# A change to a kernel

A Trainium2 kernel in raw Bass. Each change is traced through the code before it is run; then its result is given, and at the end why.

## The inputs

From the reference program:

~~~python
kernel_name = 'mk_cond_seq_d2_seqx_r2_caf0f7'
~~~

The reference program's inputs, by name, type and shape:

~~~text
x: float32 [16, 512, 512]
cond_2048: float32 [16, 1024]
mask_BxS_ff1: float32 [16, 512]
mask_BxSx1_fk1: float32 [16, 512, 1]
L0_cond_norm_w: float32 [512]
L0_cond_norm_b: float32 [512]
L0_cond_q_w: float32 [512, 512]
L0_cond_q_b: float32 [512]
L0_cond_k_w: float32 [512, 512]
L0_cond_k_b: float32 [512]
L0_cond_v_w: float32 [512, 512]
L0_cond_v_b: float32 [512]
L0_cond_emb_w: float32 [1024, 1024]
L0_cond_emb_b: float32 [1024]
L0_cond_sb_norm_w: float32 [512]
L0_cond_sb_norm_b: float32 [512]
L0_cond_out_w: float32 [512, 512]
L0_cond_out_b: float32 [512]
L1_cond_ln_w: float32 [512]
L1_cond_ln_b: float32 [512]
L1_cond_Wq: float32 [512, 512]
L1_cond_bq: float32 [512]
L1_cond_Wk: float32 [512, 512]
L1_cond_bk: float32 [512]
L1_cond_Wv: float32 [512, 512]
L1_cond_bv: float32 [512]
L1_cond_W_emb: float32 [1024, 1024]
L1_cond_b_emb: float32 [1024]
L1_cond_ln2_w: float32 [512]
L1_cond_ln2_b: float32 [512]
L1_cond_W_out: float32 [512, 512]
L1_cond_b_out: float32 [512]
~~~

## The kernel

This version passes the check below. Parts that the changes do not touch are left out, as marked.

~~~python
from contextlib import ExitStack
import concourse.bass as bass
from concourse import mybir
F32 = mybir.dt.float32
F32R = mybir.dt.float32r
ALU = mybir.AluOpType
ACT = mybir.ActivationFunctionType
AXX = mybir.AxisListType.X
P = 128
T = 512
D = 512
TT = T // P
KT = D // P
DH0 = 32
HG = P // DH0
NG = KT
SLOTS = TT * HG
LAG = 3
H0 = NG * HG
DH1 = 64
H1 = D // DH1
TE = 1024
CT = TE // P
EPS = 1e-5
BIG = 1000000.0
DMA = 16
ROWS_MAX = 98
ROWS_EXP = 100
B_ROWS = 2 * (TE // P + 2 * KT) + 3 * KT
def by_head(features):
    return features.rearrange("p (j m) -> p m j", j=HG)
def as_by_head(features):
    return features.rearrange("p (m j) -> p m j", j=HG)
def high_of_weight(act, raw, row_scale, hi, hi_done, src=lambda w: w, dst=lambda w: w):
    for kt in range(KT):
        if row_scale is None:
            act.activation(dst(hi[:, kt, :]), src(raw[:, kt, :]), ACT.Copy).then_inc(hi_done, 1)
        else:
            act.activation(dst(hi[:, kt, :]), src(raw[:, kt, :]), ACT.Copy, scale=row_scale[:, kt:kt + 1]
                           ).then_inc(hi_done, 1)
def low_of_weight(dve, raw, row_scale, hi, lo, hi_done, lo_done, src=lambda w: w, dst=lambda w: w):
    for kt in range(KT):
        dve.wait_ge(hi_done, kt + 1)
        high = dst(hi[:, kt, :].bitcast(F32))
        if row_scale is None:
            last = dve.tensor_tensor(dst(lo[:, kt, :]), src(raw[:, kt, :]), high, ALU.subtract)
        else:
            last = dve.scalar_tensor_tensor(out=dst(lo[:, kt, :]), in0=src(raw[:, kt, :]),
                                            scalar=row_scale[:, kt:kt + 1], in1=high,
                                            op0=ALU.mult, op1=ALU.subtract)
    last.then_inc(lo_done, 1)
class Shared:
    def __init__(self, nc, ctx, B):
        def sb(name, shape):
            return ctx.enter_context(nc.sbuf_tensor(name, shape, F32))
        self.ident = sb("ident", [P, P])
        self.film_a = [sb(f"film_a{i}", [P, KT, B]) for i in range(2)]
        self.film_b = [sb(f"film_b{i}", [P, KT, B]) for i in range(2)]
        self.mask1_col = sb("mask1_col", [P, TT, B])
        self.cols = sb("b_cols", [P, B_ROWS])
        self.eb = [self.cols[:, 16 * i:16 * i + 8] for i in range(2)]
        self.n2w = [self.cols[:, 16 * i + 8:16 * i + 12] for i in range(2)]
        self.n2b = [self.cols[:, 16 * i + 12:16 * i + 16] for i in range(2)]
        self.lnw, self.lnb, self.k_b = (self.cols[:, 32 + 4 * i:36 + 4 * i] for i in range(3))
def attention_phase(nc, shared, x, mask, mask1, norm_w, norm_b, q_w, q_b, k_w, k_b, v_w, v_b, cond, films, b_vectors,
                    yT_dram, sums_dram, mb_dram, mb1_dram):
    B = x.shape[0]
    with ExitStack() as ctx:
        def sb(name, shape, dt=F32):
            return ctx.enter_context(nc.sbuf_tensor(name, shape, dt))
        def bank(name):
            return ctx.enter_context(nc.psum_tensor(name, [P, 512], F32))
        def sem(name):
            return ctx.enter_context(nc.semaphore(name))
        w_hi = {n: sb(f"w{n}_hi", [P, KT, D], F32R) for n in "qkv"}
        w_lo = {n: sb(f"w{n}_lo", [P, KT, D], F32R) for n in "qkv"}
        q_stack = sb("q_stack", [P, NG, HG, T], F32R)
        k_stack = sb("k_stack", [P, NG, HG, T], F32R)
        probs = sb("probs", [P, TT, HG, T])
        probs_sum = sb("probs_sum", [P, HG, T])
        xT_hi = sb("xT_hi", [P, KT, T], F32R)
        xT_lo = sb("xT_lo", [P, KT, T], F32R)
        v_sb = sb("v_sb", [P, TT, D])
        x_sb = sb("x_sb", [P, TT, D])
        stage = {n: sb(f"{n}_stage", [P, 2, T], F32R) for n in "qk"}
        y_stage = sb("y_stage", [P, 2, T])
        sums_stage = sb("sums_stage", [P, T])
        negmax = sb("negmax", [P, SLOTS])
        shift = sb("shift", [SLOTS, 2, P], F32R)
        ident = shared.ident
        head_sel = sb("head_sel", [P, NG, DH0])
        small_rows = sb("small_rows", [2 * KT, P])
        small_cols = sb("small_cols", [P, 2 * KT])
        nw, nb = (small_cols[:, KT * i:KT * (i + 1)] for i in range(2))
        bias_cols = sb("bias_cols", [P, 2, NG])
        bias = {n: bias_cols[:, i, :] for i, n in enumerate("qk")}
        v_bias = sb("v_bias", [P, D])
        mask_col = sb("mask_col", [P, TT, B])
        raw_bias = probs_sum[:, 0:2, :]
        full_bias = probs_sum[:, 2:4, :]
        emb = [[part.rearrange("p c n -> p (c n)").rearrange("p (c n) -> p c n", c=2)
                for part in (x_sb[:, :, :], probs[:, 0, :, :], probs[:, 1, :, :], last)]
               for last in (v_sb[:, :, :], probs[:, 2, :, :])]
        cond_rows = v_sb[0:B, 0:2, :].rearrange("p a n -> p (a n)")
        b_rows = v_sb[0:B_ROWS, 2, 0:P]
        ones = y_stage[0:2, 0, :]
        condT = sb("condT", [P, CT, DH0])
        row_sel = sb("row_sel", [P, B])
        film_rows = raw_bias
        film_c = sb("film_c", [P, 2, KT, B])
        w_raw = {n: probs[:, i, :, :] for i, n in enumerate("qkv")}
        mb_full = probs[0:B, 3, 0, :]
        mb1_full = y_stage[0:B, 1, :]
        mask_full = sums_stage[0:B, :]
        mb = probs[0:B, 3, 1:3, :]
        nb_rep = probs[:, 3, 3, :].rearrange("p (k c) -> p k c", k=KT)
        stats = sb("stats", [P, TT, 6])
        mv = sb("mv", [P, TT, 2])
        var_eps = sb("var_eps", [P, TT])
        rstd = sb("rstd", [P, TT])
        minus_half = sb("minus_half", [P, TT])
        max_bank = [bank(f"max_bank{i}") for i in range(2)]
        exp_bank = [bank(f"exp_bank{i}") for i in range(2)]
        y_bank = bank("y_bank")
        sums_bank = bank("sums_bank")
        work_bank = [bank(f"work_bank{i}") for i in range(2)]
        ident_zero, ident_done = sem("ident_zero"), sem("ident_done")
        norm_in, bias_in, mask_in = sem("norm_in"), sem("bias_in"), sem("mask_in")
        cond_in, b_rows_in, emb_in = sem("cond_in"), sem("b_rows_in"), sem("emb_in")
        cond_act, cond_turned, condT_done = sem("cond_act"), sem("cond_turned"), sem("condT_done")
        film_full, film_copied, row_sel_done = sem("film_full"), sem("film_copied"), sem("row_sel_done")
        film_made, film_step = sem("film_made"), sem("film_step")
        ones_set, ones_in, head_sel_zero = sem("ones_set"), sem("ones_in"), sem("head_sel_zero")
        w_in = {n: sem(f"w{n}_in") for n in "qkv"}
        cols_made, cols_done = sem("cols_made"), sem("cols_done")
        nb_rep_done = sem("nb_rep_done")
        w_hi_done, w_split = {n: sem(f"w{n}_hi_done") for n in "qkv"}, sem("w_split")
        bias_made, bias_full, v_bias_done = sem("bias_made"), sem("bias_full"), sem("v_bias_done")
        bias_turned, bias_done = sem("bias_turned"), sem("bias_done")
        mb_step, mb_stored = sem("mb_step"), sem("mb_stored")
        x_in, ln_stats = sem("x_in"), sem("ln_stats")
        rstd_done, xhat_done = sem("rstd_done"), sem("xhat_done")
        work_full, work_read = sem("work_full"), sem("work_read")
        hi_done = sem("hi_done")
        stack_in = [sem(f"stack_in{g}") for g in range(NG)]
        shift_hi, shift_in = sem("shift_hi"), [sem(f"shift_in{g}") for g in range(NG)]
        max_full, max_done = sem("max_full"), sem("max_done")
        exp_full, exp_done = sem("exp_full"), sem("exp_done")
        probs_added, pv_done = sem("probs_added"), sem("pv_done")
        v_done, v_added = sem("v_done"), sem("v_added")
        y_read, y_stored = sem("y_read"), [sem(f"y_stored{i}") for i in range(2)]
        sums_full, sums_read, sums_stored = sem("sums_full"), sem("sums_read"), sem("sums_stored")
        def projections(g, last):
            early, late = (8, 9, 10, 11), (13, 14, 15, 15)
            pair = [("q", "q", (g + 2) % NG, (0, 1, 2, 3)), ("k", "k", (g + 2) % NG, (4, 5, 6, 7))]
            if g == 0:
                return pair + [("v2", "v", 2, early), ("v3", "v", 3, late)]
            if g == 1:
                return pair
            if last:
                return []
            if g == 2:
                return pair + [("q1", "q", 1, late)]
            return [("k", "k", 1, (0, 1, 2, 3)), ("v0", "v", 0, (5, 7, 8, 9)), ("v1", "v", 1, late)]
        X_TURNS = (8, 10, 11, 13)
        MAX_TURN = 12
        def uses_of(g, last):
            at = [(slots[0], name) for name, _, _, slots in projections(g, last)]
            if g == 1 and not last:
                at += [(k, f"x{tt}") for tt, k in enumerate(X_TURNS)]
            if not last or g < NG - 1:
                at += [(MAX_TURN, "m")]
            return [name for _, name in sorted(at)]
        FIRST_USES = [f"x{tt}" for tt in range(TT)] + ["q0", "k0", "q1", "k1", "m", "v0", "v1"]
        USES = sum(len(uses_of(g, False)) for g in range(NG))
        assert USES % 2 == 0
        def maxima(k):
            return range(min(k * 3 // 2, SLOTS), min((k + 1) * 3 // 2, SLOTS))
        def exp_of(b, g, k):
            if k >= LAG:
                return b, g, k - LAG
            return (b, g - 1, k - LAG + SLOTS) if g else (b - 1, NG - 1, k - LAG + SLOTS)
        def use(b, g, what, last=False):
            n = len(FIRST_USES) + sum(len(uses_of(h, last)) for h in range(g)) + uses_of(g, last).index(what)
            return n, b * USES + n
        def step_of(b, g):
            return b * NG + g
        STACK_DMAS = 2 * 3 + 1
        order = {n: dict(src=by_head, dst=as_by_head) if n in "qk" else {} for n in "qkv"}
        def add_probs(eng, s, mt, first=False):
            eng.wait_ge(exp_done, SLOTS * s + HG * (mt + 1))
            if mt == 1:
                if not first:
                    eng.wait_ge(sums_full, s)
                so_far = probs[:, 0, :, :]
            else:
                eng.wait_ge(probs_added, (TT - 1) * s + mt - 1)
                so_far = probs_sum[:, :, :]
            eng.tensor_tensor(probs_sum[:, :, :], so_far, probs[:, mt, :, :], ALU.add
                               ).then_inc(probs_added, 1)
        block = ctx.enter_context(nc.Block())
        @block.sync
        def _(sp):
            sp.dma_start(x_sb[:, :, :], x[0].rearrange("(t p) d -> p t d", p=P)).then_inc(x_in, DMA)
            for i, src in enumerate((norm_w, norm_b)):
                sp.dma_start(small_rows[KT * i:KT * (i + 1), :], src.rearrange("(t p) -> t p", p=P)
                             ).then_inc(norm_in, DMA)
            def load_weight(n, w):
                sp.dma_start(w_raw[n], w.rearrange("(t p) n -> p t n", p=P)).then_inc(w_in[n], DMA)
            def load_emb(i, part):
                sp.dma_start(emb[i][part], films[i][part * 2 * P:(part + 1) * 2 * P, :]
                             .rearrange("(c p) n -> p c n", p=P)).then_inc(emb_in, DMA)
            load_weight("q", q_w)
            sp.dma_start(mask_full, mask).then_inc(mask_in, DMA)
            sp.dma_start(mb1_full, mask1).then_inc(mask_in, DMA)
            load_weight("k", k_w)
            sp.dma_start(cond_rows, cond).then_inc(cond_in, DMA)
            for dst, src in ((raw_bias[:, 0, :], q_b), (raw_bias[:, 1, :], k_b), (v_bias[:, :], v_b)):
                sp.dma_start(dst, src.partition_broadcast(P)).then_inc(bias_in, DMA)
            load_weight("v", v_w)
            at = 0
            for v in b_vectors:
                n = v.shape[0] // P
                sp.dma_start(b_rows[at:at + n, :], v.rearrange("(t p) -> t p", p=P)).then_inc(b_rows_in, DMA)
                at += n
            sp.wait_ge(mb_step, 6)
            sp.dma_start(mb_dram, mb).then_inc(mb_stored, DMA)
            sp.dma_start(mb1_dram, mb1_full).then_inc(mb_stored, DMA)
            sp.wait_ge(mb_stored, 2 * DMA)
            def mask_rows(b, g):
                sp.dma_start(k_stack[96:98, g, :, :].bitcast(F32),
                             mb_dram[b].unsqueeze(1).broadcast_to([2, HG, T])).then_inc(stack_in[g], DMA)
            def stack(n, g):
                parts = {"q": (0, 1, 0), "k": (0, 0, 1)}[n]
                dst = {"q": q_stack, "k": k_stack}[n]
                for row, part in enumerate(parts):
                    sp.dma_start(dst[DH0 * row:DH0 * row + DH0, g, :, :].bitcast(F32),
                                 stage[n][:, part, :].bitcast(F32)).then_inc(stack_in[g], DMA)
            def shift_rows(b, g, count):
                sp.wait_ge(work_read, count)
                for part in range(2):
                    sp.dma_start(q_stack[ROWS_MAX + part:ROWS_MAX + part + 1, g, :, :].bitcast(F32),
                                 shift[:, part, :].bitcast(F32)).then_inc(shift_in[g], DMA)
            sp.wait_ge(ones_set, 1)
            for rows in (q_stack[96:98, :, :, :], k_stack[98:100, :, :, :]):
                sp.dma_start(rows.bitcast(F32).rearrange("p g j t -> p (g j) t"),
                             ones.unsqueeze(1).broadcast_to([2, NG * HG, T])).then_inc(ones_in, DMA)
            mask_rows(0, 0)
            mask_rows(0, 1)
            sp.wait_ge(work_full, TT)
            load_emb(0, 0)
            for i in range(2):
                sp.wait_ge(w_split, i + 1)
                sp.wait_ge(bias_made, i + 1)
                load_emb(0, 1 + i)
            sp.wait_ge(cols_made, 3)
            load_emb(0, 3)
            for g in range(2):
                for i, n in enumerate("qk"):
                    sp.wait_ge(work_read, TT + 2 * g + i + 1)
                    stack(n, g)
            sp.wait_ge(film_full, 1)
            sp.wait_ge(w_split, 3)
            sp.wait_ge(bias_made, 3)
            for part in range(4):
                load_emb(1, part)
            shift_rows(0, 0, FIRST_USES.index("m") + 1)
            def step(b, g, last=False, first=False):
                def copied(name):
                    sp.wait_ge(work_read, use(b, g, name, last)[1] + 1)
                has_next = not last or g < NG - 2
                s_b, s_g = (b, g + 2) if g + 2 < NG else (b + 1, g + 2 - NG)
                if has_next:
                    if not (first and g + 2 < NG):
                        sp.wait_ge(exp_full, SLOTS * (step_of(b, g) - 1))
                    mask_rows(s_b, s_g)
                if g == 2 and not last:
                    sp.wait_ge(work_full, use(b, 1, f"x{TT - 1}")[1] + 1)
                    if not (type(b) is int and b + 2 >= B):
                        load_x(b + 2)
                if has_next and g < NG - 1:
                    copied("q")
                    stack("q", s_g)
                if not (first and g == 0):
                    store_y(b, g - 1) if g else store_y(b - 1, NG - 1)
                if has_next:
                    copied("k")
                    stack("k", s_g)
                if g == 0 and not first:
                    store_sums(b - 1)
                if not last or g < NG - 1:
                    n_b, n_g = (b, g + 1) if g + 1 < NG else (b + 1, 0)
                    shift_rows(n_b, n_g, use(b, g, "m", last)[1] + 1)
                if g == 2 and not last:
                    sp.wait_ge(exp_full, SLOTS * step_of(b, g))
                    copied("q1")
                    stack("q", 1)
            def load_x(b):
                sp.dma_start(x_sb[:, :, :], x[b].rearrange("(t p) d -> p t d", p=P)).then_inc(x_in, DMA)
            def store_y(b, g):
                sp.wait_ge(y_read, step_of(b, g) + 1)
                sp.dma_start(yT_dram[b].rearrange("(j g l) t -> g j l t", j=HG, g=NG)[g], y_stage[:, g % 2, :]).then_inc(y_stored[g % 2], DMA)
            def store_sums(b):
                sp.wait_ge(sums_read, b + 1)
                for j in range(HG):
                    sp.dma_start(sums_dram[b][NG * j:NG * j + NG, :], sums_stage[DH0 * j:DH0 * j + NG, :]
                                 ).then_inc(sums_stored, DMA)
            sp.wait_ge(film_full, 2)
            load_x(1)
            for g in range(NG):
                step(0, g, first=True)
            with sp.Fori(1, B - 2) as b:
                for g in range(NG):
                    step(b, g)
            for g in range(NG):
                step(B - 2, g)
            for g in range(NG):
                step(B - 1, g, last=True)
            store_y(B - 1, NG - 1)
            store_sums(B - 1)
            for i in range(2):
                sp.wait_ge(y_stored[i], DMA * B * NG // 2)
            sp.wait_ge(sums_stored, DMA * HG * B)
        @block.gpsimd
        def _(pool):
            pool.memset(minus_half[:, :], -0.5).then_inc(ident_zero, 1)
            pool.memset(ident[:, :], 0.0).then_inc(ident_zero, 1)
            pool.wait_ge(ident_zero, 2)
            pool.affine_select(out=ident[:, :], in_=ident[:, :], compare_op=ALU.not_equal, fill=1.0,
                               base=0, pattern=[[-1, P]], channel_multiplier=1).then_inc(ident_done, 1)
            def inverse_deviation(b):
                pool.wait_ge(ln_stats, 3 * (b + 1))
                if not (type(b) is int and b == 0):
                    pool.wait_ge(xhat_done, TT * b)
                pool.tensor_tensor(rstd[:, :], var_eps[:, :], minus_half[:, :], ALU.pow).then_inc(rstd_done, 1)
            def step(b, g, first=False, last=False):
                s = step_of(b, g)
                if last and g == NG - 1:
                    return
                add_probs(pool, s, 1, first)
                add_probs(pool, s, 2)
                if g == 0 and not last:
                    inverse_deviation(b + 1)
                add_probs(pool, s, 3)
            inverse_deviation(0)
            for g in range(NG):
                step(0, g, first=(g == 0))
            with pool.Fori(1, B - 1) as b:
                for g in range(NG):
                    step(b, g)
            for g in range(NG):
                step(B - 1, g, last=True)
        @block.tensor
        def _(pe):
            def three_passes(out, lhs, rhs):
                n = 0
                for kt in range(KT):
                    for a, c in ((0, 0), (0, 1), (1, 0)):
                        last = pe.matmul(out, lhs(a, kt), rhs(c, kt), start=(n == 0), stop=(n == 3 * KT - 1))
                        n += 1
                return last
            wq_parts = {n: (w_hi[n], w_lo[n]) for n in "qkv"}
            xT = (xT_hi, xT_lo)
            def take_bank(n):
                static, number = n
                if static >= 2:
                    pe.wait_ge(work_read, number - 1)
                return work_bank[static % 2][:, :]
            def project_quarter(what, g, out, kt, first, stop):
                for i, (a, c) in enumerate(((0, 0), (0, 1), (1, 0))):
                    if what in "qk":
                        lhs, rhs = wq_parts[what][a][:, kt, g * P:(g + 1) * P], xT[c][:, kt, :]
                    else:
                        lhs, rhs = xT[c][:, kt, g * P:(g + 1) * P], wq_parts["v"][a][:, kt, :]
                    last = pe.matmul(out, lhs, rhs, start=(first and i == 0), stop=(stop and i == 2))
                if stop:
                    last.then_inc(work_full, 1)
            def transpose_x(tt, number):
                out = take_bank(number)
                for kt in range(KT):
                    last = pe.transpose(out[:, kt * P:(kt + 1) * P], x_sb[:, tt, kt * P:(kt + 1) * P], ident[:, :])
                last.then_inc(work_full, 1)
            def max_scores(b, g, m, first=False):
                j, nt = m // TT, m % TT
                if m == 0:
                    pe.wait_ge(stack_in[g], DMA * STACK_DMAS * (b + 1))
                if not (first and m < 2):
                    pe.wait_ge(max_done, SLOTS * step_of(b, g) + m - 1)
                pe.matmul(max_bank[m % 2][:, :], q_stack[0:ROWS_MAX, g, j, nt * P:(nt + 1) * P],
                          k_stack[0:ROWS_MAX, g, j, :], start=True, stop=True).then_inc(max_full, 1)
            def transpose_max(b, g, number):
                out = take_bank(number)
                pe.wait_ge(max_done, SLOTS * (step_of(b, g) + 1))
                pe.transpose(out[0:SLOTS, 0:P], negmax[:, :], ident[:, :]).then_inc(work_full, 1)
            def exp_scores(b, g, k, first=False):
                mt, j = k // HG, k % HG
                if k == 0:
                    pe.wait_ge(shift_in[g], 2 * DMA * (b + 1))
                if not (first and k < 2):
                    pe.wait_ge(exp_done, SLOTS * step_of(b, g) + k - 1)
                pe.matmul(exp_bank[k % 2][:, :], k_stack[0:ROWS_EXP, g, j, mt * P:(mt + 1) * P],
                          q_stack[0:ROWS_EXP, g, j, :], start=True, stop=True).then_inc(exp_full, 1)
            def weigh_values(b, g, mt):
                s = step_of(b, g)
                pe.wait_ge(exp_done, SLOTS * s + HG * (mt + 1))
                pe.wait_ge(v_done, TT * b + mt + 1)
                if mt == 0 and not (type(s) is int and s == 0):
                    pe.wait_ge(y_read, s)
                for j in range(HG):
                    last = pe.matmul(y_bank[DH0 * j:DH0 * (j + 1), :],
                                     v_sb[:, mt, P * j + DH0 * g:P * j + DH0 * (g + 1)],
                                     probs[:, mt, j, :], start=(mt == 0), stop=(mt == TT - 1))
                last.then_inc(pv_done, 1)
            def sum_probs(b, g):
                s = step_of(b, g)
                pe.wait_ge(probs_added, (TT - 1) * (s + 1))
                if type(s) is int and s == 0:
                    pe.wait_ge(film_step, 2)
                if g == 0 and not (type(b) is int and b == 0):
                    pe.wait_ge(sums_read, b)
                for j in range(HG):
                    last = pe.matmul(sums_bank[DH0 * j:DH0 * (j + 1), :], head_sel[:, g, :],
                                     probs_sum[:, j, :], start=(g == 0), stop=(g == NG - 1))
                last.then_inc(sums_full, 1)
            def bias_product(n, out):
                pe.wait_ge(w_in[n], DMA)
                for kt in range(KT):
                    last = pe.matmul(out[:, :], nb_rep[:, kt, :], w_raw[n][:, kt, :], start=(kt == 0), stop=(kt == KT - 1))
                last.then_inc(bias_made, 1)
            def film_products(i):
                pe.wait_ge(emb_in, DMA * 4 * (i + 1))
                for half, out in enumerate((sums_bank, y_bank)):
                    for c in range(CT // HG):
                        for j in range(HG):
                            last = pe.matmul(out[DH0 * j:DH0 * (j + 1), :], condT[:, HG * c + j, :],
                                             emb[i][2 * c + j // 2][:, j % 2, half * D:(half + 1) * D], start=(c == 0), stop=(c == CT // HG - 1))
                last.then_inc(film_full, 1)
            def film_columns(i):
                pe.wait_ge(film_copied, 2 * (i + 1))
                for dt in range(TE // P):
                    last = pe.matmul((exp_bank[1], sums_bank)[i][:, dt * B:(dt + 1) * B],
                                     film_rows.rearrange("p h n -> p (h n)")[:, dt * P:(dt + 1) * P], row_sel[:, :],
                                     start=True, stop=True)
                last.then_inc(film_made, 1)
            pe.wait_ge(ident_done, 1)
            pe.wait_ge(norm_in, 2 * DMA)
            pe.transpose(max_bank[0][:, 0:2 * KT], small_rows[:, :], ident[0:2 * KT, 0:2 * KT]).then_inc(cols_made, 1)
            pe.wait_ge(mask_in, 2 * DMA)
            for i, m in enumerate((mask_full, mb1_full)):
                for tt in range(TT):
                    last = pe.transpose(max_bank[1][:, (i * TT + tt) * B:(i * TT + tt + 1) * B], m[:, tt * P:(tt + 1) * P],
                                        ident[0:B, 0:B])
            last.then_inc(cols_made, 1)
            pe.wait_ge(cond_act, 1)
            for ct in range(CT):
                last = pe.transpose(y_bank[:, ct * B:(ct + 1) * B], cond_rows[:, ct * P:(ct + 1) * P], ident[0:B, 0:B])
            last.then_inc(cond_turned, 1)
            for tt in range(TT):
                pe.wait_ge(xhat_done, tt + 1)
                transpose_x(tt, (tt, tt))
            def project(what, g, number):
                out = take_bank((number, number))
                for kt in range(KT):
                    project_quarter(what, g, out, kt, kt == 0, kt == KT - 1)
            pe.wait_ge(nb_rep_done, 1)
            for i, what in enumerate("qk"):
                bias_product(what, exp_bank[i])
                if i == 0:
                    pe.wait_ge(work_read, TT)
                pe.wait_ge(w_split, i + 1)
                project(what, 0, TT + i)
                pe.wait_ge(bias_full, i + 1)
                for g in range(NG):
                    last = pe.transpose(exp_bank[i][:, g * P:(g + 1) * P], full_bias[:, i, g * P:(g + 1) * P], ident[:, :])
                last.then_inc(bias_turned, 1)
            pe.wait_ge(cols_done, 1)
            pe.wait_ge(b_rows_in, DMA * len(b_vectors))
            pe.transpose(max_bank[0][:, 0:B_ROWS], b_rows, ident[0:B_ROWS, 0:B_ROWS]).then_inc(cols_made, 1)
            pe.wait_ge(condT_done, 1)
            project("q", 1, TT + 2)
            project("k", 1, TT + 3)
            film_products(0)
            pe.wait_ge(cols_done, 3)
            for m in range(SLOTS):
                max_scores(0, 0, m, first=True)
                if m == 2:
                    pe.wait_ge(film_copied, 2)
                    bias_product("v", y_bank)
                if m == 8:
                    pe.wait_ge(row_sel_done, 1)
                    pe.wait_ge(bias_done, 2)
                    film_columns(0)
            n = TT + 4
            transpose_max(0, 0, (n, n))
            pe.wait_ge(w_split, 3)
# ... lines 496 to 501 left out
            def exp_slot(b, g, e, first=False):
                exp_scores(b, g, e, first)
                before = (b, g - 1) if g else (b - 1, NG - 1)
                if e in (6, 10, 14):
                    weigh_values(b, g, (e - 6) // 4)
                if e == 2 and not first:
                    weigh_values(*before, TT - 1)
                if e == 7 and not first:
                    sum_probs(*before)
            def step(b, g, last=False, first=False):
                banks = {}
                has_next = not last or g < NG - 1
                n_b, n_g = (b, g + 1) if g + 1 < NG else (b + 1, 0)
                for k in range(SLOTS):
                    if not (first and g == 0 and k < LAG):
                        exp_slot(*exp_of(b, g, k), first and g == 0)
# ... lines 518 to 524 left out
                    for name, what, tile, slots in projections(g, last):
                        for kt in range(KT):
# ... lines 527 to 532 left out
                            project_quarter(what, tile, banks[name], kt, kt == 0, kt == KT - 1)
                    if g == 1 and not last and k in X_TURNS:
                        tt = X_TURNS.index(k)
                        pe.wait_ge(xhat_done, TT * (b + 1) + tt + 1)
                        transpose_x(tt, use(b, 1, f"x{tt}"))
# ... lines 538 to 545 left out
            for g in range(NG):
                step(B - 1, g, last=True)
            for e in range(SLOTS - LAG, SLOTS):
                exp_slot(B - 1, NG - 1, e)
            weigh_values(B - 1, NG - 1, TT - 1)
            sum_probs(B - 1, NG - 1)
        @block.scalar
        def _(act):
            def high_of_x(tt, number, count):
                act.wait_ge(work_full, number + 1)
                act.activation(xT_hi[:, :, tt * P:(tt + 1) * P],
                               work_bank[count % 2][:, :].rearrange("p (k t) -> p k t", k=KT),
                               ACT.Copy).then_inc(hi_done, 1)
            def high_of(what, g, number, count):
                act.wait_ge(work_full, number + 1)
                act.activation(stage[what][:, 0, :], work_bank[count % 2][:, :], ACT.Identity,
                               bias=bias[what][:, g:g + 1]).then_inc(hi_done, 1)
            def mask_value(b, mt, number):
                act.wait_ge(work_read, number + 1)
                act.activation(v_sb[:, mt, :], v_sb[:, mt, :], ACT.Copy, scale=mask_scale(b, mt)
                               ).then_inc(v_done, 1)
            def mask_scale(b, mt):
                return mask_col[:, mt, bass.ds(b, 1)]
            def exp(b, g, k, first=False):
                mt, j = k // HG, k % HG
                s = step_of(b, g)
                act.wait_ge(exp_full, SLOTS * s + k + 1)
                if j == 0 and not first:
                    act.wait_ge(pv_done, TT * (s - 1) + mt + 1)
                    act.wait_ge(probs_added, (TT - 1) * (s - 1) + max(mt, 1))
                act.activation(probs[:, mt, j, :], exp_bank[k % 2][:, :], ACT.Exp).then_inc(exp_done, 1)
            def copy_y(b, g):
                s = step_of(b, g)
                act.wait_ge(pv_done, TT * (s + 1))
                if not (type(b) is int and b == 0 and g < 2):
                    act.wait_ge(y_stored[g % 2], DMA * (b * (NG // 2) + g // 2))
                act.activation(y_stage[:, g % 2, :], y_bank[:, :], ACT.Copy).then_inc(y_read, 1)
            def copy_sums(b):
                act.wait_ge(sums_full, NG * (b + 1))
                if not (type(b) is int and b == 0):
                    act.wait_ge(sums_stored, DMA * HG * b)
                act.activation(sums_stage[:, :], sums_bank[:, :], ACT.Copy).then_inc(sums_read, 1)
            def high_of_w(n):
                act.wait_ge(w_in[n], DMA)
                high_of_weight(act, w_raw[n], nw, w_hi[n], w_hi_done[n], **order[n])
            def copy_film(i):
                act.wait_ge(film_full, i + 1)
                for half, src in enumerate((sums_bank, y_bank)):
                    act.activation(film_rows[:, half, :], src[:, :], ACT.Copy).then_inc(film_copied, 1)
# ... lines 595 to 615 left out
            def exp_slot(b, g, e, first=False):
                exp(b, g, e, first)
                if e == 2 and not first:
                    copy_y(*((b, g - 1) if g else (b - 1, NG - 1)))
                if e == 8 and g == 0 and not first:
                    copy_sums(b - 1)
            def step(b, g, last=False, first=False):
                for k in range(SLOTS):
                    if not (first and g == 0 and k < LAG):
                        exp_slot(*exp_of(b, g, k), first and g == 0)
                    for name, what, tile, slots in projections(g, last):
                        if k == slots[-1] and what in "qk":
# ... lines 628 to 631 left out
                            high_of(what, tile, number, static)
                    if g == 1 and not last and k in X_TURNS:
                        tt = X_TURNS.index(k)
                        static, number = use(b, 1, f"x{tt}")
                        high_of_x(tt, number, static)
# ... lines 637 to 647 left out
            for g in range(NG):
                step(B - 1, g, last=True)
            for e in range(SLOTS - LAG, SLOTS):
                exp_slot(B - 1, NG - 1, e)
            copy_y(B - 1, NG - 1)
            copy_sums(B - 1)
        @block.vector
        def _(dve):
# ... lines 656 to 667 left out
            def normalise_x(b, tiles):
                dve.wait_ge(rstd_done, b + 1)
                for tt in tiles:
                    dve.tensor_scalar(x_sb[:, tt, :], x_sb[:, tt, :], mv[:, tt, 0:1], rstd[:, tt:tt + 1],
                                      ALU.subtract, ALU.mult).then_inc(xhat_done, 1)
            def low_of_x(tt, static, hi_count):
                dve.wait_ge(hi_done, hi_count)
                cols = slice(tt * P, (tt + 1) * P)
                dve.tensor_tensor(xT_lo[:, :, cols], work_bank[static % 2][:, :].rearrange("p (k t) -> p k t", k=KT),
                                  xT_hi[:, :, cols].bitcast(F32), ALU.subtract).then_inc(work_read, 1)
            def low_of(what, g, static, hi_count):
                dve.wait_ge(hi_done, hi_count)
                dve.scalar_tensor_tensor(out=stage[what][:, 1, :], in0=work_bank[static % 2][:, :],
                                         scalar=bias[what][:, g:g + 1], in1=stage[what][:, 0, :].bitcast(F32),
                                         op0=ALU.add, op1=ALU.subtract).then_inc(work_read, 1)
            def add_value_bias(b, mt, static, number):
                dve.wait_ge(work_full, number + 1)
                if not (type(b) is int and b == 0):
                    dve.wait_ge(pv_done, TT * (step_of(b, 0) - 1) + mt + 1)
                dve.tensor_tensor(v_sb[:, mt, :], work_bank[static % 2][:, :], v_bias[:, :], ALU.add
                                  ).then_inc(work_read, 1)
            def maximum(b, g, m):
                dve.wait_ge(max_full, SLOTS * step_of(b, g) + m + 1)
                dve.tensor_reduce(negmax[:, m:m + 1], max_bank[m % 2][:, :], AXX, ALU.max, negate=True
                                  ).then_inc(max_done, 1)
            def split_shift(b, g, static, number):
                s = step_of(b, g)
                dve.wait_ge(work_full, number + 1)
                if not (type(s) is int and s == 0):
                    p_b, p_g = (b, g - 1) if g else (b - 1, NG - 1)
                    dve.wait_ge(shift_in[p_g], 2 * DMA * (p_b + 1))
                dve.tensor_copy(shift[:, 0, :], work_bank[static % 2][0:SLOTS, 0:P]).then_inc(shift_hi, 1)
                dve.wait_ge(shift_hi, s + 1)
                dve.tensor_tensor(shift[:, 1, :], work_bank[static % 2][0:SLOTS, 0:P],
                                  shift[:, 0, :].bitcast(F32), ALU.subtract).then_inc(work_read, 1)
            dve.memset(ones, 1.0).then_inc(ones_set, 1)
# ... lines 704 to 728 left out
            def low_of_w(n):
                low_of_weight(dve, w_raw[n], nw, w_hi[n], w_lo[n], w_hi_done[n], w_split, **order[n])
# ... lines 731 to 734 left out
            def add_bias(i):
                dve.wait_ge(bias_made, i + 1)
                dve.tensor_tensor(as_by_head(full_bias[:, i, :]), by_head(exp_bank[i][:, :]), by_head(raw_bias[:, i, :]),
                                  ALU.add).then_inc(bias_full, 1)
            def copy_bias(i):
                dve.wait_ge(bias_turned, i + 1)
                dve.tensor_copy(bias_cols[:, i, :], exp_bank[i][:, :].rearrange("p (g c) -> p g c", g=NG)[:, :, 0]
                                ).then_inc(bias_done, 1)
# ... lines 743 to 759 left out
            def by_row(column):
                return column.unsqueeze(2).broadcast_to([P, KT, B])
            film_a, film_b = shared.film_a, shared.film_b
            def add_film_bias(i):
                dve.wait_ge(film_made, i + 1)
                e = (exp_bank[1], sums_bank)[i][:, 0:2 * KT * B].rearrange("p (c b) -> p c b", b=B)
                dve.tensor_tensor(film_a[i][:, :, :], e[:, 0:KT, :], by_row(shared.eb[i][:, 0:KT]), ALU.add)
                dve.tensor_tensor(film_b[i][:, :, :], e[:, KT:2 * KT, :], by_row(shared.eb[i][:, KT:2 * KT]), ALU.add
                                  ).then_inc(film_step, 1)
# ... lines 769 to 771 left out
            n -= 1
            for m in range(SLOTS):
                maximum(0, 0, m)
                if m == 6:
# ... lines 776 to 798 left out
            HIGHS = 2 * NG + TT
            def high_count(b, g, name):
                of_row = [(h, n) for h in range(NG) for n in uses_of(h, False) if n[0] in "qkx"]
                return TT + 4 + HIGHS * b + of_row.index((g, name)) + 1
            def step(b, g, last=False):
                has_next = not last or g < NG - 1
                n_b, n_g = (b, g + 1) if g + 1 < NG else (b + 1, 0)
                for k in range(SLOTS):
                    if has_next:
                        for m in maxima(k):
# ... lines 809 to 812 left out
                    if g == 1 and not last and 3 <= k < 3 + TT:
                        normalise_x(b + 1, [k - 3])
                    if g == 1 and not last and k - 1 in X_TURNS:
                        tt = X_TURNS.index(k - 1)
                        low_of_x(tt, use(b, 1, f"x{tt}")[0], high_count(b, 1, f"x{tt}"))
                    if k == 11 and (g == 0 or (g == NG - 1 and not last)):
# ... lines 819 to 838 left out
            for mt in range(1, TT):
                add_probs(dve, step_of(B - 1, NG - 1), mt)
def projection_phase(nc, shared, x, out0_w, out0_b, q_w, q_b, k_w, v_w, v_b, out1_w, out1_b, yT_dram, sums_dram,
                     mb_dram, out):
    B = x.shape[0]
    SILUS = KT - 1
    with ExitStack() as ctx:
        def sb(name, shape, dt=F32):
            return ctx.enter_context(nc.sbuf_tensor(name, shape, dt))
        def sem(name):
            return ctx.enter_context(nc.semaphore(name))
        WEIGHTS = ("out0", "q", "k", "v", "out1")
# ... lines 851 to 854 left out
        def tiles(area, i):
            return area[:, i, :].rearrange("p (t n) -> p t n", t=TT)
# ... lines 857 to 885 left out
        RING = 6
        work_bank = [ctx.enter_context(nc.psum_tensor(f"b_work{i}", [P, 512], F32)) for i in range(RING)]
        sums_bank = ctx.enter_context(nc.psum_tensor("b_sums_bank", [P, 512], F32))
        att_bank = ctx.enter_context(nc.psum_tensor("b_att_bank", [P, 512], F32))
# ... lines 890 to 908 left out
        def tiles_of(letters):
            return [(c, tile) for c in letters for tile in range(TILES)]
        TILES = 4
        ORDER = tiles_of("KLAVMSH") + [("Q", 0), ("Q", 1)] + tiles_of("C") + [("Q", 2), ("Q", 3)] + tiles_of("XJY")
        FIRST = "ASCX"
        def order_of(kind):
            return [u for u in ORDER if not (kind == "first" and u[0] in "LM" or kind == "last" and u[0] in FIRST)]
        PER_ROW = len(ORDER)
        assert PER_ROW % RING == 0
        def use(kind, b, what, tile):
            if kind == "start":
                n = TILES * FIRST.index(what) + tile
                return n, n
            if kind == "end":
                n = len(order_of("last")) + TILES * "LM".index(what) + tile
            else:
                n = order_of(kind).index((what, tile))
            n += TILES * len(FIRST) - (0 if kind == "first" else TILES * 2)
            return n, PER_ROW * b + n
        def bank(u):
            return work_bank[u[0] % RING][:, :]
        def reads(b, u):
            return (PER_ROW // RING) * b + u[0] // RING
        def wait_read(eng, kind, b, what, tile):
            u = use(kind, b, what, tile)
            eng.wait_ge(bank_read[u[0] % RING], reads(b, u) + 1)
        def wait_x1T(eng, kind, b):
            for kt in range(KT):
                if kind == "first":
                    wait_read(eng, "start", 0, "X", kt)
                else:
                    wait_read(eng, "mid", b - 1, "X", kt)
        def film_columns(film, kt, b):
            return film[:, kt, bass.ds(b, 1)]
# ... lines 943 to 945 left out
            def load_y(b):
                sp.dma_start(yT_sb, yT_dram[b].rearrange("(g p) t -> p g t", p=P)).then_inc(y_in, DMA)
                sp.dma_start(sums_sb[:, :], sums_dram[b]).then_inc(y_in, DMA)
            def load_x(b, tt):
                sp.dma_start(x_sb[:, tt, :], x[b][tt * P:(tt + 1) * P, :]).then_inc(x_in[tt], DMA)
            def load_mask_bias(b):
                sp.dma_start(mask_bias[:, :], mb_dram[b].partition_broadcast(P)).then_inc(mask_bias_in, DMA)
            def load_weight(n, w):
                sp.dma_start(w_raw[n], w.rearrange("(t p) n -> p t n", p=P)).then_inc(w_in[n], DMA)
# ... lines 955 to 982 left out
            def store(kind, b, row, tt):
                wait_read(sp, kind, b, "M", tt)
                sp.dma_start(out[row][tt * P:(tt + 1) * P, :], result[:, tt, :]).then_inc(stored[tt], DMA)
# ... lines 986 to 996 left out
            def take(kind, b, what, tile):
                u = use(kind, b, what, tile)
                if u[0] >= RING:
                    pe.wait_ge(bank_read[u[0] % RING], reads(b, u))
                return bank(u)
            def three_passes(out, lhs, rhs):
                for kt in range(KT):
                    for a, c in ((0, 0), (0, 1), (1, 0)):
                        last = pe.matmul(out, lhs(a, kt), rhs(c, kt), start=(kt == 0 and a + c == 0),
                                         stop=(kt == KT - 1 and a == 1))
                last.then_inc(work_full, 1)
            def weights(n):
                return w_hi[n], w_lo[n]
            x1T, sT = (x1T_hi, x1T_lo), (sT_hi, sT_lo)
            def by_position(kind, b, what, tile, actT, w):
                out = take(kind, b, what, tile)
                three_passes(out, lambda a, kt: actT[a][:, kt, tile * P:(tile + 1) * P],
                             lambda c, kt: w[c][:, kt, :])
            def by_feature(kind, b, what, tile, w, actT):
                out = take(kind, b, what, tile)
                three_passes(out, lambda a, kt: w[a][:, kt, tile * P:(tile + 1) * P],
                             lambda c, kt: actT[c][:, kt, :])
            def turn(kind, b, what, tile, src):
                out = take(kind, b, what, tile)
                for i in range(4):
                    last = pe.transpose(out[:, i * P:(i + 1) * P], src(i), ident[:, :])
                last.then_inc(work_full, 1)
# ... lines 1024 to 1034 left out
            def S(kind, b, row):
                pe.wait_ge(hat_done["y0"], TT * (row + 1))
                for kt in range(KT):
                    turn(kind, b, "S", kt, lambda i: yn[:, i, kt * P:(kt + 1) * P])
            def C(kind, b, count):
                pe.wait_ge(sT_lo_done, count)
                for tt in range(TT):
                    by_position(kind, b, "C", tt, sT, weights("out0"))
            def X(kind, b, row):
                pe.wait_ge(hat_done["x1"], TT * (row + 1))
                for kt in range(KT):
                    turn(kind, b, "X", kt, lambda i: x1hat[:, i, kt * P:(kt + 1) * P])
            def K(kind, b):
                wait_x1T(pe, kind, b)
                for g in range(NG):
                    by_feature(kind, b, "K", g, weights("k"), x1T)
            def V(kind, b):
                for tt in range(TT):
                    by_position(kind, b, "V", tt, x1T, weights("v"))
            def H(kind, b):
                pe.wait_ge(k_exp_done, NG * (b + 1))
                for tt in range(TT):
                    turn(kind, b, "H", tt, lambda i: ekT[:, i, tt * P:(tt + 1) * P])
            def Q(kind, b, tiles):
                for tt in tiles:
                    by_position(kind, b, "Q", tt, x1T, weights("q"))
# ... lines 1061 to 1071 left out
            def J(kind, b):
                pe.wait_ge(q_exp_done, TT * (b + 1))
                for p in range(KT):
                    turn(kind, b, "J", p, lambda i: q_sb[:, i, p * P:(p + 1) * P])
            def Y(kind, b):
                for p in range(KT):
                    wait_read(pe, kind, b, "J", p)
                pe.wait_ge(att_done, b + 1)
                for tt in range(TT):
                    out = take(kind, b, "Y", tt)
                    for p in range(KT):
                        last = pe.matmul(out[:, p * P:(p + 1) * P], eqT[:, p, tt * P:(tt + 1) * P],
                                         att_bd[:, p, :], start=True, stop=True)
                    last.then_inc(work_full, 1)
            def L(kind, b, row):
                pe.wait_ge(hat_done["y1"], TT * (row + 1))
                for kt in range(KT):
                    turn(kind, b, "L", kt, lambda i: yn[:, i, kt * P:(kt + 1) * P])
            def M(kind, b, count):
                pe.wait_ge(sT_lo_done, count)
                for tt in range(TT):
                    by_position(kind, b, "M", tt, sT, weights("out1"))
            def bias_product(n, out):
                pe.wait_ge(w_in[n], DMA)
                for kt in range(KT):
                    last = pe.matmul(out[:, :], lnb_rep[:, kt, :], w_raw[n][:, kt, :], start=(kt == 0), stop=(kt == KT - 1))
                last.then_inc(bias_made, 1)
# ... lines 1099 to 1155 left out
            def copies(kind, b, what, dst, last_reader):
                for i in range(4):
                    u = use(kind, b, what, i)
                    act.wait_ge(work_full, u[1] + 1)
                    act.activation(dst(i), bank(u), ACT.Copy
                                   ).then_inc(bank_read[u[0] % RING] if last_reader else x1T_hi_done, 1)
            def high_of_w(n):
                act.wait_ge(w_in[n], DMA)
                high_of_weight(act, w_raw[n], None if n in ("out0", "out1") else shared.lnw, w_hi[n], w_hi_done[n])
# ... lines 1165 to 1199 left out
            def inverse_deviation(n, row):
                pool.wait_ge(ln_step[n], 3 * (row + 1))
                pool.tensor_tensor(rstd[n][:, :], var_eps[n][:, :], minus_half[:, :], ALU.pow).then_inc(rstd_done[n], 1)
            def low_of_silu(count):
                for kt in range(KT):
                    pool.wait_ge(sT_hi_done, count + kt + 1)
                    pool.tensor_tensor(sT_lo[:, kt, :], silu[:, kt % SILUS, :], sT_hi[:, kt, :].bitcast(F32), ALU.subtract
                                       ).then_inc(sT_lo_done, 1)
            def bias_x(row):
                for tt in range(TT):
                    pool.wait_ge(x_in[tt], DMA * (row + 1))
                    pool.tensor_tensor(x_sb[:, tt, :], x_sb[:, tt, :], rows["out0"][:, :], ALU.add).then_inc(x_biased, 1)
            def bias_result(row, tiles):
                for tt in tiles:
                    pool.wait_ge(hat_done["x1"], TT * row + tt + 1)
                    if not (type(row) is int and row == 0):
                        pool.wait_ge(stored[tt], DMA * row)
                    pool.tensor_tensor(result[:, tt, :], x_sb[:, tt, :], rows["out1"][:, :], ALU.add
                                       ).then_inc(result_biased, 1)
# ... lines 1219 to 1254 left out
            def full(u):
                dve.wait_ge(work_full, u[1] + 1)
            def read(u):
                return bank_read[u[0] % RING]
# ... lines 1259 to 1273 left out
            def normalise(n, row, src, dst):
                dve.wait_ge(rstd_done[n], row + 1)
                for tt in range(TT):
                    dve.tensor_scalar(dst[:, tt, :], src[:, tt, :], mv[n][:, tt, 0:1], rstd[n][:, tt:tt + 1],
                                      ALU.subtract, ALU.mult).then_inc(hat_done[n], 1)
            def normalised_heads(kind, b, what, rec, split, order, n, row):
                def write(tt):
                    u = use(kind, b, what, tt)
                    full(u)
                    dve.tensor_tensor(yn[:, tt, :].rearrange(split, **order), bank(u).rearrange(split, **order),
                                      rec(tt), ALU.mult).then_inc(read(u), 1)
                statistics(n, row, yn, write, lambda tt: wait_read(dve, kind, b, what, tt))
            def A(kind, b, row):
                dve.wait_ge(sums_turned, row + 1)
                dve.reciprocal(rinv0[:, :, :], sums_bank[:, 0:TT * H0].rearrange("p (t h) -> p t h", t=TT)
                               ).then_inc(rinv0_done, 1)
                dve.wait_ge(rinv0_done, row + 1)
                normalised_heads(kind, b, "A",
                                 lambda tt: rinv0[:, tt, :].unsqueeze(2).broadcast_to([P, H0, DH0]),
                                 "p (h l) -> p h l", dict(h=H0), "y0", row)
            def Y(kind, b):
                dve.wait_ge(qrec_done, b + 1)
                normalised_heads(kind, b, "Y",
                                 lambda tt: qrec[:, tt, :].unsqueeze(2).broadcast_to([P, H1, DH1]),
                                 "p (h d) -> p h d", dict(h=H1), "y1", b)
            def highs_of_silu(kind, b, what):
                for kt in range(KT):
                    wait_read(dve, kind, b, what, kt)
                    dve.tensor_copy(sT_hi[:, kt, :], silu[:, kt % SILUS, :]).then_inc(sT_hi_done, 1)
            def C(kind, b, row):
                def write(tt):
                    dve.wait_ge(x_biased, TT * row + tt + 1)
                    u = use(kind, b, "C", tt)
                    full(u)
                    dve.tensor_tensor(x_sb[:, tt, :], bank(u), x_sb[:, tt, :], ALU.add).then_inc(read(u), 1)
                statistics("x1", row, x_sb, write, lambda tt: wait_read(dve, kind, b, "C", tt))
            def X(kind, b, row, kt):
                u = use(kind, b, "X", kt)
                dve.wait_ge(x1T_hi_done, KT * row + kt + 1)
                dve.tensor_tensor(x1T_lo[:, kt, :], bank(u), x1T_hi[:, kt, :].bitcast(F32), ALU.subtract
                                  ).then_inc(read(u), 1)
            def k_tile(kind, b, g):
                u = use(kind, b, "K", g)
                full(u)
                dve.scalar_tensor_tensor(out=ekT[:, g, :], in0=bank(u), scalar=k_bias[:, g:g + 1],
                                         in1=mask_bias[:, :], op0=ALU.add, op1=ALU.add).then_inc(read(u), 1)
            def k_max(kind, b, g):
                wait_read(dve, kind, b, "K", g)
                dve.tensor_reduce(kmax[:, g:g + 1], ekT[:, g, :], AXX, ALU.max, negate=True).then_inc(k_max_done, 1)
            def q_tile(kind, b, tt):
                u = use(kind, b, "Q", tt)
                full(u)
                dve.tensor_tensor(q_sb[:, tt, :], bank(u), rows["q"][:, :], ALU.add).then_inc(read(u), 1)
            def q_max(kind, b, tt):
                wait_read(dve, kind, b, "Q", tt)
                dve.tensor_reduce(qmax[:, tt, :], q_sb[:, tt, :].rearrange("p (h d) -> p h d", h=H1), AXX, ALU.max,
                                  negate=True).then_inc(q_max_done, 1)
            def add_row(kind, b, what, tt, dst, row):
                u = use(kind, b, what, tt)
                full(u)
                dve.tensor_tensor(dst[:, tt, :], bank(u), row, ALU.add).then_inc(read(u), 1)
            def add_result(kind, b, row):
                for tt in range(TT):
                    dve.wait_ge(result_biased, TT * row + tt + 1)
                    add_row(kind, b, "M", tt, result, result[:, tt, :])
            def low_of_w(n):
                low_of_weight(dve, w_raw[n], None if n in ("out0", "out1") else shared.lnw, w_hi[n], w_lo[n],
                              w_hi_done[n], w_split)
# ... lines 1342 to 1424 left out
_NAMES = ["x", "cond_2048", "mask_BxS_ff1", "mask_BxSx1_fk1", "L0_cond_norm_w", "L0_cond_norm_b", "L0_cond_q_w",
# ... lines 1426 to 1429 left out
def build(nc, i, out):
    B = i["x"].shape[0]
    yT_dram = nc.dram_tensor("yT_scratch", (B, D, T), F32, kind="Internal").ap()
    sums_dram = nc.dram_tensor("sums_scratch", (B, NG * HG, T), F32, kind="Internal").ap()
    mb0_dram = nc.dram_tensor("mask_bias0_scratch", (B, 2, T), F32, kind="Internal").ap()
    mb1_dram = nc.dram_tensor("mask_bias1_scratch", (B, T), F32, kind="Internal").ap()
# ... lines 1436 to 1448 left out
def kernel(**inputs):
# ... lines 1450 to 1454 left out
    for name in _NAMES:
        a = np.ascontiguousarray(inputs[name])
        arrays[f"in_{name}"] = a
        aps[name] = nc.dram_tensor(f"in_{name}", a.shape, mybir.dt.from_np(a.dtype), kind="ExternalInput").ap()
    out = nc.dram_tensor("out_x", arrays["in_x"].shape, F32, kind="ExternalOutput").ap()
# ... lines 1460 to 1463 left out
~~~

## The check

Each version is built for the chip and then run in the instruction-level simulator with its race detector on. The run must end, and the outputs must be finite and agree with the reference within bounds. A version can fail by a data race, a semaphore race, a deadlock, NaN or inf, wrong values, a read of memory that it has not written, or a refusal by the build. The simulator fills memory that was never written with NaN and refuses most reads of bytes that still belong to an earlier tile. The race detector takes semaphore waits and drains, with what follows from them, as order. Queue order serves between TensorE's matmuls and transposes, except in the row-tile case below; on another engine it does not order a compute instruction's write after an earlier compute instruction's read, whatever the distance. It also counts as data races, when nothing orders them, two engines on one PSUM bank and 32-partition quadrant, reads included; two matmuls from different row tiles of one tiling mode into one bank and quadrant; and two Pool instructions in which different Q7 cores both read or both write the same 16 partitions, the cores being counted from each operand's start partition. A wait on an engine's compute instruction covers its earlier compute instructions. Most reads of SBUF or PSUM bytes last written under another tensor's name are refused, padding included.

## Change 1, to the kernel above

~~~diff
--- before.py
+++ after.py
@@ -162,7 +162,7 @@
             if g == 2:
                 return pair + [("q1", "q", 1, late)]
             return [("k", "k", 1, (0, 1, 2, 3)), ("v0", "v", 0, (5, 7, 8, 9)), ("v1", "v", 1, late)]
-        X_TURNS = (8, 10, 11, 13)
+        X_TURNS = (8, 10, 13, 15)
         MAX_TURN = 12
         def uses_of(g, last):
             at = [(slots[0], name) for name, _, _, slots in projections(g, last)]
~~~

### Trace

1. The diff has one hunk. `X_TURNS` goes from `(8, 10, 11, 13)` to `(8, 10, 13, 15)`: x2 moves from turn 11 to 13 and x3 from 13 to 15, in group 1 of every non-last row. It feeds `uses_of` (numbering of `work_bank` uses), the PE `transpose_x`, the ACT `high_of_x` and the DVE `low_of_x`. Semaphores touched: `work_full`, `work_read`, `hi_done`, `xhat_done`.

2. Numbering. `FIRST_USES` has 11 entries, uses 0 to 10. Group 0 sorts as q, k, v2, m, v3: 11 to 15. Group 1 was q, k, x0, x1, x2, m, x3; it becomes q 16, k 17, x0 18, x1 19, m 20, x2 21, x3 22. Group 2 is q 23, k 24, m 25, q1 26. Group 3 is k 27, v0 28, m 29, v1 30. `USES` stays 5+7+4+4 = 20, so `assert USES % 2 == 0` holds and bank parity is stable across rows.

3. Does PE still issue in that order? `MAX_TURN = 12` falls between turns 10 and 13, matching the sorted list. The PE code tests `k in X_TURNS` with k from 0 to 15, so all four transposes are reached, each ending in `last.then_inc(work_full, 1)`. `normalise_x` runs at DVE turns 3 to 6, before any of them. Nothing wrong on PE.

4. ACT: `if g == 1 and not last and k in X_TURNS` again reaches 8, 10, 13 and 15, so `high_of_x` runs four times and `hi_done` gains four. `high_count` orders only q, k and x names, and moving m past x2 leaves that order unchanged. This side closes.

5. DVE: the test is `k - 1 in X_TURNS`, inside `for k in range(SLOTS)` with `SLOTS = TT * HG = 16`. Turns 8, 10 and 13 give k = 9, 11 and 14. Turn 15 would need k = 16, but the last k is 15. Before the change the last was k = 14. So is `low_of_x(3, ...)` ever issued for rows 1 onward? The printed step call depends on this condition alone, and no trip satisfies it. The instruction for x3 is not traced, and with it go the write of `xT_lo[:, :, 384:512]` and one `.then_inc(work_read, 1)`.

6. Consequence in row 0. After x2 (use 21) is read, `work_read` is 22; it should reach 23 after x3. `take_bank` waits `work_read, number - 1`. Use 23 needs 22 and passes that wait. Its read gives 23; use 24 needs 23, and its read gives 24. From here the count is one short: two-deep buffering has become one-deep. SP's `copied("q")` wants 24 and is met only by k's read; `copied("k")` wants 25 and is met only by m's. Whether an unseen wait in the omitted PE and ACT step lines already stops row 0 cannot be told; a shortage of one can survive the printed waits.

7. Row 1, through the `Fori`. At its group 1 the same increment is missed again, so the shortage becomes two. Row 1 numbers are 20 higher: x2 is 41, x3 is 42, group 2's q is 43. With all reads through 41 done the count is 42 - 1 = 41. PE takes use 43 by `pe.wait_ge(work_read, 42)`. The only remaining unread use is x3, whose DVE reader does not exist. The next increment could come only from the `low_of` of use 43, which needs ACT's `high_of`, which waits `work_full` of 44, which PE posts only after this wait. That is a closed cycle. It holds for every schedule if row 0 was survived.

8. Could a race come first? A missing increment makes each `work_read` wait pass later, never earlier, and DVE increments come from a single engine. PE's reuse of bank 0 by use 24 comes after use 23's `low_of`, which waited for a `hi_done` count including x3's high. The printed lines show no earlier bank conflict. Stale `xT_lo` columns, still holding row 0's data, would give wrong values, but the run does not reach its end to compare them.

9. Weighing: the lost `work_read` increment is certain, and it closes a cycle by row 1 at the latest. The stale low parts rank behind it. The forecast is a hang.

Verdict before the run: it deadlocks (chance of passing: 2 in 100).

### Result

The version deadlocked.

~~~text
DeadlockException: Deadlock detected!
simulate(): machine quiescent with 19 timeline(s) still parked — deadlock:
  core 0 I-1199: parked on SemWait { wait: SyncWait { sync_type: semaphore, id: 141, ant_name: Some("work_read"), wait_mode: sem_ge_imm, wait_value: Some(23), wait_reg: None }, receive_overhead_ns: 12 }
  core 0 I-151: parked on SemWait { wait: SyncWait { sync_type: semaphore, id: 141, ant_name: Some("work_read"), wait_mode: sem_ge_imm, wait_value: Some(24), wait_reg: None }, receive_overhead_ns: 0 }
  core 0 I-2930: parked on SemWait { wait: SyncWait { sync_type: semaphore, id: 154, ant_name: Some("exp_full"), wait_mode: sem_ge_imm, wait_value: Some(31), wait_reg: None }, receive_overhead_ns: 8 }
  core 0 I-4041: parked on SemWait { wait: SyncWait { sync_type: semaphore, id: 152, ant_name: Some("max_full"), wait_mode: sem_ge_imm, wait_value: Some(50), wait_reg: None }, receive_overhead_ns: 7 }
[cut]
~~~

## Trying a fix

Step 5 found the fault: turn 15 has no DVE read. Step 6 had the count of 22 after x2: `work_read` stays there, so 23 (I-1199, likely PE in a left-out line) and SP's 24 for `copied("q")` (I-151) fail in row 0. The repair issues x3's `low_of_x` within turn 15.

~~~diff
--- before.py
+++ after.py
@@ -813,6 +813,7 @@
                     if g == 1 and not last and 3 <= k < 3 + TT:
                         normalise_x(b + 1, [k - 3])
-                    if g == 1 and not last and k - 1 in X_TURNS:
-                        tt = X_TURNS.index(k - 1)
+                    x_reads = [min(turn + 1, SLOTS - 1) for turn in X_TURNS]
+                    if g == 1 and not last and k in x_reads:
+                        tt = x_reads.index(k)
                         low_of_x(tt, use(b, 1, f"x{tt}")[0], high_count(b, 1, f"x{tt}"))
                     if k == 11 and (g == 0 or (g == NG - 1 and not last)):
~~~

DVE reads now fall at 9, 11, 14 and 15, so `work_read` regains its increment and `xT_lo` its last columns. At turn 15 DVE waits for ACT's x3 copy, which needs only PE's transpose; no cycle is visible. Use m now precedes x2: its `split_shift` must come before the read at turn 14, as it likely already did for x3. The left-out lines are the remaining risk. Chance of passing: 88 in 100.

The patched version passed the check.

The run confirms the cure: x3's read is issued again and its increment restored, with every turn of the change kept; the patched version was not run on a chip. x3 gives up the one-turn gap between its transpose and DVE's read, while x0 to x2 keep theirs. Where `split_shift` stands in DVE's left-out lines was a guess; the pass is consistent with it but does not show it.

## Why change 1 failed

A table turn that an engine handles only by a test one turn later in its loop must leave that engine a later turn. DVE's `if g == 1 and not last and k - 1 in X_TURNS:` runs inside `for k in range(SLOTS)`, so the last usable turn is 14. Before the change the last entry, 13, kept the read inside the loop.

A chip would hang too: the increment is not in the program, and the Trainium skill's page on debugging hangs lists unsatisfiable semaphore waits as a cause. No chip run is shown (not run).

The trace in hindsight. The forecast of a hang was right, and step 5 decided it. The uses 18 to 23 and the count of 22 after x2 recount correctly. Step 6 left open whether omitted waits stop row 0; the message settles that row 0 stops, at group 2, so step 7's row 1 cycle was never reached. The wait for 23 is still parked, so the read of use 23, which step 6 expected to give 23, never came. Step 6's view that a shortage of one "can survive the printed waits" stays untested. Step 8's stale `xT_lo` columns are the same missing instruction's second effect, and the patched version issues that instruction.

To carry over. When a change moves a turn in a schedule table, check every engine that uses the table with an offset: here `k - 1 in X_TURNS` needs the last turn to be at most `SLOTS - 2`, or a reader and its increment silently vanish.
